# A change to a kernel

A Trainium2 kernel in raw Bass. Each change is traced through the code before it is run; then its result is given, and at the end why.

## The kernel

This version passes the check below. Parts that the changes do not touch are left out, as marked.

~~~python
import numpy as np
import concourse.bass as bass
from concourse import mybir
from contextlib import ExitStack
F32, BF16, I32 = mybir.dt.float32, mybir.dt.bfloat16, mybir.dt.int32
ALU, ACT, AX = mybir.AluOpType, mybir.ActivationFunctionType, mybir.AxisListType
P = 128
def build_program(nc, x, src, dst, edge_weight, Ws, bs, aw, ab, Wq, Wk, Wv, Wo, bo, ln1_g, ln1_b, W1, b1, W2, b2,
                  ln2_g, ln2_b, W_fx, b_fx, W_x, b_x, W_slice, b_slice, W_q, W_k, W_v, W_out, b_out,
                  temperature, out):
    N, D = x.shape
    NE = src.shape[0]
    HG, _, DG = Ws.shape
    DEPTH, FF = b1.shape
    HM = 8
    DH = D // HM
    HF = temperature.shape[1]
    DF = W_slice.shape[0]
    G = W_slice.shape[1]
    SL = HF * G
    PAIRS = HF // 2
    R = 125
    NT = N // R
    assert NT * R == N and DF == 64 and G == 64 and DH == 32 and D == 256 and FF == 1024
    GT = 4
    groups = [(t, min(GT, NT - t)) for t in range(0, NT, GT)]
    NGR = len(groups)
    KC = D // P
    FB = FF // P
# ... lines 30 to 32 left out
    LAST = DEPTH - 1
    tiles = lambda s: groups[s][1]
    cols_of = lambda s: groups[s][1] * R
    pairs = lambda s: groups[s][1] // 2
# ... lines 37 to 42 left out
    BLK, HB = TE * P, TH * P
    NB = -(-((NE + NT * (HB - 1)) // HB) // 2)
    NH = 2 * NB
    SLOTS = NB * TE
# ... lines 47 to 51 left out
    COUNT_STEP = 4 + NT // 2 + 3
    HALF_STEPS = NT // 4 + 1
    SORT_STEPS = COUNT_STEP + 1 + 2 * HALF_STEPS
    stages = []
    def put(us, stage, *at):
        stages.append(((stage, *at), us))
    def feed_forward_up(l, s):
# ... lines 59 to 107 stand in the diff
    for k in range(SORT_STEPS):
        beside.append((at, ("sort", k)))
        at += 16.0 if at < mixed else 7.5
        if k == COUNT_STEP + HALF_STEPS:
            sorted_half = at
# ... lines 113 to 127 stand in the diff
    order += [item for _, item in beside]
    for s in range(NGR + 1):
        if s < NGR:
            order.append(("slice_logits", s))
        if s + 1 < NGR:
            order.append(("join", s + 1))
        if s >= 1:
            order.append(("slice_sums", s - 1))
        if s < NGR:
            order.append(("slice_norm", s))
# ... lines 138 to 149 stand in the diff
    for item in [("setup",), *order]:
        a_at[item], v_at[item] = na, nv
        na += A_FILLS[item[0]](*item[1:]) if item[0] in A_FILLS else 0
        nv += V_FILLS[item[0]](*item[1:]) if item[0] in V_FILLS else 0
        nv += item == ("sort", COUNT_STEP)
# ... lines 155 to 166 left out
    with ctx:
        sb = lambda name, shape, dt=F32: ctx.enter_context(nc.sbuf_tensor(name, shape, dt))
        sem = lambda name: ctx.enter_context(nc.semaphore(name))
# ... lines 170 to 182 left out
        NLN = DEPTH * KC
# ... lines 184 to 191 left out
        h2b = sb("h2", [R, GT * D])
        hT1 = sb("hT1", [P, KC * GT * R])
        hT2 = sb("hT2", [P, KC * GT * R])
        qn = sb("qn", [R, GT * D])
        ekT = sb("ekT", [P, KC * GT * R])
        ek = sb("ek", [R, GT * D])
        qT_out = sb("qT_out", [P, KC * GT * R])
        qT_in = sb("qT_in", [P, KC * GT * R])
        gT = sb("gT", [P, FB * GT * R])
# ... lines 201 to 210 left out
        qst = sb("qst", [P, 32])
        kst = sb("kst", [P, 32])
# ... lines 213 to 221 left out
        col_ln = lambda kind, l, c: cols[:, kind * NLN + l * KC + c:kind * NLN + l * KC + c + 1]
        col_b1 = lambda l, f: cols[:, 4 * NLN + l * FB + f:4 * NLN + l * FB + f + 1]
        bias_rows = lambda at, n: bias3[:, at:at + n]
        bc = lambda ap, shape: ap.to_broadcast(shape)
        by_tile = lambda ap: ap.rearrange("p (t n) -> p t n", n=D)
# ... lines 227 to 229 left out
        by_chunk = lambda ap: ap.rearrange("p (c n) -> p c n", c=KC)
        q_rows = lambda s: by_chunk(q_d[s])[:, :, 0:cols_of(s)]
        weights = lambda l: Wqkv[l % 2][:, :].rearrange("p (c n) -> p c n", c=KC)
# ... lines 233 to 290 left out
        whole, rest = SLOTS // P, SLOTS % P
# ... lines 292 to 328 left out
        d_cols, d_wf, d_bias, d_ws = sem("d_cols"), sem("d_wf"), sem("d_bias"), sem("d_wslice")
        d_flat, d_flatout, d_flatin = sem("d_flat"), sem("d_flatout"), sem("d_flatin")
        d_wls, d_wls_in = sem("d_wls"), sem("d_wls_in")
        d_edges, d_blank, d_rec, d_recload = sem("d_edges"), sem("d_rec_init"), sem("d_rec"), sem("d_recload")
        d_rows, d_rowsin = sem("d_rows"), [sem(f"d_rowsin{i}") for i in range(4)]
        d_tid, d_tidload = sem("d_tid"), sem("d_tidload")
        d_wqkv = [sem("d_wqkv0"), sem("d_wqkv1")]
# ... lines 336 to 342 stand in the diff
        d_out = [sem(f"d_out{i}") for i in range(3)]
        a_full, a_done, v_full, v_done = sem("a_full"), sem("a_done"), sem("v_full"), sem("v_done")
        e_full, e_done = [sem(f"e_full{i}") for i in range(2)], [sem(f"e_done{i}") for i in range(2)]
        p_step, p_const, x_norm, blank_set, thr_set = (sem("p_step"), sem("p_const"), sem("x_norm"), sem("blank_set"),
                                                       sem("thr_set"))
        v_step, v_const, x_stat = sem("v_step"), sem("v_const"), sem("x_stat")
        wf_set, bias_set, bx_set = sem("wf_set"), sem("bias_set"), sem("bx_set")
        flat_set, h1_set, h2_set, asf_set = sem("flat_set"), sem("h1_set"), sem("h2_set"), sem("asf_set")
        q_set, k_diff, k_bias, kh_set = sem("q_set"), sem("k_diff"), sem("k_bias"), sem("kh_set")
        cnt_set, tid_set, pos_set = sem("cnt_set"), sem("tid_set"), sem("pos_set")
        oh_set, ohT_set, sc_set, p_set = sem("oh_set"), sem("ohT_set"), sem("sc_set"), sem("p_set")
        as_set, ew_set, tot_set, join_set, sw_set, wbd_zero = sem("as_set"), sem("ew_set"), sem("tot_set"), sem("join_set"), sem("sw_set"), sem("wbd_zero")
        lg_set, pbd_set = sem("lg_set"), sem("pbd_set")
        q_exp, k_alpha, w_relu, w_exp, sw_exp, lg_exp = (sem("q_exp"), sem("k_alpha"), sem("w_relu"), sem("w_exp"),
                                                         sem("sw_exp"), sem("lg_exp"))
        nth = lambda p, s: NGR * p + s + 1
        use = lambda p, s: NGR * p + s
        x_loaded = lambda p, s: (d_x[use(p, s) % 3], 16 * (use(p, s) // 3 + 1))
        x_stored = lambda p, s: (d_xst[use(p, s) % 3], 16 * (use(p, s) // 3 + 1))
        x_of = lambda p, s: xs[use(p, s) % 3]
# ... lines 363 to 372 stand in the diff
        weight_parts = lambda j: ew_d[:, TE * j:TE * (j + 1), :].rearrange("k t p -> k (t p)")
        rows_in = lambda j: (d_rowsin[j % 4], 32 * (j // 4 + 1))
        block = ctx.enter_context(nc.Block())
        @block.sync
        def _(e):
            def load_x(p, s, source):
                slot, _ = x_loaded(p, s)
# ... lines 380 to 388 left out
            def store_x(p, s, d):
                slot, _ = x_stored(p, s)
# ... lines 391 to 398 left out
            def fetch_x(l, s):
                e.wait_ge(*x_stored(l, s))
                load_x(l + 1, s, x_d[l % 2])
# ... lines 402 to 444 left out
            for stage, *at in order:
# ... lines 446 to 454 left out
                elif stage == "feats":
                    s, = at
                    e.wait_ge(a_done, a_end("feats", s))
                    e.dma_start(node_rows(table_d, s), fv[:, 0:tiles(s), 0:ROW]).then_inc(d_table, 16)
                    e.wait_ge(x_norm, s + 1)
                    store_x(0, s, x_d[0])
# ... lines 461 to 469 stand in the diff
                elif stage == "sort" and at[0] == 0:
# ... lines 471 to 488 left out
                elif stage == "rows":
                    e.wait_ge(a_done, a_end("rows"))
# ... lines 491 to 496 left out
                elif stage == "finish":
                    l, = at
                    if l == LAST:
                        e.wait_ge(a_done, a_end("finish", LAST))
                        e.wait_ge(d_wls, 16)
                        e.dma_start(wls, wls_d).then_inc(d_wls_in, 16)
# ... lines 503 to 526 stand in the diff
                elif stage == "total":
                    s, = at
                    e.wait_ge(tot_set, s + 1)
                    store_x(DEPTH, s, x_d[DEPTH % 2])
# ... lines 531 to 534 left out
                elif stage == "join" and 1 <= at[0] < NGR - 1:
                    s, = at
                    e.wait_ge(*x_stored(DEPTH, s + 1))
                    load_x(DEPTH + 1, s + 1, x_d[DEPTH % 2])
                elif stage == "slice_sums":
                    s, = at
                    e.wait_ge(a_done, a_end("slice_sums", s))
                    e.dma_start(by_pair(sw_d[s])[:, :, 0:cols_of(s)], by_pair(swT)[:, :, 0:cols_of(s)])\
                        .then_inc(d_sw, 16)
# ... lines 544 to 550 stand in the diff
                    for j, a in enumerate((W_q, W_k, W_v)):
# ... lines 552 to 556 left out
                elif stage == "output":
                    s, = at
                    e.wait_ge(v_done, v_end("output", s))
                    e.dma_start(node_rows(out, s), tiles_of(x_of(DEPTH + 2, s), s)).then_inc(d_out[use(DEPTH + 2, s) % 3], 16)
# ... lines 561 to 565 left out
        def _(e):
            steps = 0
            def step(instruction):
                nonlocal steps
                instruction.then_inc(p_step, 1)
                steps += 1
                e.wait_ge(p_step, steps)
            def normalise(s):
                X, stats = by_tile(x_of(0, s)[:, :]), st_x[s % 2]
                e.wait_ge(x_stat, s + 1)
                for i in range(tiles(s)):
                    o = e.tensor_scalar(X[:, i, :], X[:, i, :], stats[0:R, 32 + 2 * i:33 + 2 * i],
                                        stats[0:R, 56 + i:57 + i], ALU.subtract, ALU.mult)
                o.then_inc(x_norm, 1)
# ... lines 580 to 622 left out
        def _(e):
            def full(n):
                e.wait_ge(a_full, n + 1)
                return bank_a[n % NA]
            def evict(n, to, of, func=ACT.Copy, **k):
                e.activation(to, of, func, **k).then_inc(a_done, 1)
            def transposed(n, to, nt, affine=None):
                for c in range(KC):
                    b = full(n + c)
                    o = to[:, c * GT * R:c * GT * R + nt * R]
                    if affine:
                        evict(n + c, o, b[:, 0:nt * R], ACT.Identity, scale=affine[0](c), bias=affine[1](c))
                    else:
# ... lines 636 to 649 stand in the diff
            b = full(n)
            evict(n, cols[:, 0:NCOL], b[:, 0:NCOL])
            for q in range(PAIRS):
                b = full(n + 1 + q)
                evict(n + 1 + q, wxT[:, q, :], b[:, 0:D])
            for item in order:
# ... lines 656 to 659 left out
                elif stage == "feats":
                    s, = at
                    if s:
                        e.wait_ge(d_table, 16 * s)
                        e.wait_ge(asf_set, s)
                    for i in range(tiles(s)):
                        b = full(n + i)
# ... lines 667 to 689 stand in the diff
                    if s:
                        e.wait_ge(k_diff, (NGR - 1) * l + s)
                        e.activation(kstate["al"], kstate["al"], ACT.Exp, scale=SCALE_MIX).then_inc(k_alpha, 1)
                    e.wait_ge(k_bias, nth(l, s))
                    for c in range(KC):
# ... lines 695 to 708 stand in the diff
                    l, = at
                    for k in range(KC):
                        b = full(n + k)
                        evict(n + k, khT[:, k * D:(k + 1) * D], b[:, 0:D], ACT.Identity, scale=col_ln(0, l, k),
                              bias=col_ln(1, l, k))
                    b = full(n + KC)
# ... lines 715 to 775 left out
        def _(e):
            steps = 0
            def step(instruction):
                nonlocal steps
                instruction.then_inc(v_step, 1)
                steps += 1
                e.wait_ge(v_step, steps)
            def full(n):
                e.wait_ge(v_full, n + 1)
                return bank_v[n % NV]
# ... lines 786 to 805 left out
            def normalise(X, to, nt):
                step(statistics(X, nt, st))
                for i in range(nt):
                    o = e.tensor_scalar(to[:, i, :], X[:, i, :], st[0:R, 32 + 2 * i:33 + 2 * i],
                                        st[0:R, 56 + i:57 + i], ALU.subtract, ALU.mult)
                return o
# ... lines 812 to 979 left out
            for item in order:
# ... lines 981 to 986 left out
                elif stage == "feats":
                    s, = at
                    X, to = by_tile(x_of(0, s)[:, :]), by_tile(h1_of(0, s)[:, :])
# ... lines 990 to 997 left out
                elif stage == "keys":
# ... lines 999 to 1007 left out
                    else:
                        step(e.tensor_tensor(mg, mg, m, ALU.max))
                        e.tensor_tensor(al, m, mg, ALU.subtract).then_inc(k_diff, 1)
                        e.wait_ge(k_diff, (NGR - 1) * l + s)
# ... lines 1012 to 1025 stand in the diff
                    else:
# ... lines 1027 to 1040 stand in the diff
                    else:
                        for c in range(KC):
                            o = e.scalar_tensor_tensor(kh[:, c * D:(c + 1) * D], kh[:, c * D:(c + 1) * D],
                                                       kstate["al"][:, c:c + 1], b[:, c * D:(c + 1) * D], ALU.mult,
                                                       ALU.add)
                        o.then_inc(v_done, 1)
                elif stage == "finish":
                    l, = at
                    rs = kst[:, 12:14]
                    step(e.reciprocal(rs, kstate["s"]))
                    for c in range(KC):
                        o = e.tensor_scalar(kh[:, c * D:(c + 1) * D], kh[:, c * D:(c + 1) * D], rs[:, c:c + 1], None,
                                            ALU.mult)
                    o.then_inc(kh_set, 1)
                    b = full(n)
                    for c in range(KC):
# ... lines 1057 to 1077 stand in the diff
                elif stage == "edges":
                    a3 = as3[:, :].rearrange("p (t k h) -> p t k h", k=3, h=HG)
                    for k in range(3):
                        step(e.tensor_copy(a3[:, :, k, :], bc(awe[:, :].unsqueeze(1), [P, NT, HG])))
                        if k < 2:
                            step(e.tensor_tensor(awe[:, :], awe[:, :], a3[:, 0, k, :], ALU.subtract))
# ... lines 1084 to 1103 left out
                elif stage == "edge":
# ... lines 1105 to 1136 left out
                    if 3 <= k <= NB + 2:
                        row_at = [e.value_load(tids[0:1, i:i + 1], min_val=0, max_val=(NT - 1) * ROW)
                                  for i in (2 * (k - 3), 2 * (k - 3) + 1)]
                elif stage == "total":
# ... lines 1141 to 1147 stand in the diff
                    t0, nt = groups[s]
                    a = accv[:, t0 * ROW:(t0 + nt) * ROW].rearrange("p (t n) -> p t n", n=ROW)
                    gr = grs[:, 0:nt * HG].rearrange("p (t h) -> p t h", h=HG)
                    if s == 0:
                        e.wait_ge(e_done[1], NB)
# ... lines 1153 to 1156 left out
                    e.wait_ge(*x_loaded(DEPTH + 1, s))
                    e.tensor_tensor(x1, x1, tiles_of(x_of(DEPTH + 1, s), s), ALU.add).then_inc(join_set, 1)
                    e.wait_ge(join_set, s + 1)
                    normalise(x1, by_tile(h3[s % 3][:, :]), nt).then_inc(h1_set, 1)
                elif stage == "slice_logits":
                    s, = at
                    sa = sws[s % 2][:, 0:tiles(s) * SL].rearrange("p (h g) -> p h g", g=G)
                    for i in range(tiles(s)):
                        b = full(n + i)
                        bv = b[0:R, :].rearrange("p (h g) -> p h g", g=G)
                        mx = gsts[s % 2][:, i * HF:(i + 1) * HF]
# ... lines 1168 to 1187 left out
                elif stage == "tokens":
# ... lines 1189 to 1205 left out
                    bv, lv, pv = by_pair(b[:, 0:PAIRS * P]), by_pair(lg), by_pair(pbd)
# ... lines 1207 to 1221 left out
                elif stage == "output":
                    s, = at
                    t0 = groups[s][0]
                    X = x_of(DEPTH + 2, s)
# ... lines 1226 to 1233 left out
        def _(e):
# ... lines 1235 to 1238 left out
            def into_v(n):
                if n >= NV:
                    e.wait_ge(v_done, n - NV + 1)
                return bank_v[n % NV]
            def transposed(n, X, nt):
                for c in range(KC):
                    b = into_a(n + c)
                    for i in range(nt):
                        o = e.transpose(b[:, i * R:(i + 1) * R], X[:, i, c * P:(c + 1) * P], ident[0:R, 0:R])
                    o.then_inc(a_full, 1)
            e.wait_ge(p_const, 1)
            e.wait_ge(d_cols, 96)
            na, nv = a_at[("setup",)], v_at[("setup",)]
# ... lines 1252 to 1267 left out
            for item in order:
                stage, *at = item
                na, nv = a_at[item], v_at[item]
# ... lines 1271 to 1282 left out
                elif stage == "feats":
                    s, = at
                    hv = by_chunk(hT2[:, :])
# ... lines 1286 to 1288 left out
                    for i in range(tiles(s)):
                        b = into_a(na + i)
                        for k in range(KC):
                            if i == 0:
                                e.wait_ge(a_done, a_at[("x_t", s)] + k + 1)
                            e.matmul(b[0:R, 0:WF], hv[:, k, i * R:(i + 1) * R], Wf[:, k, :], start=k == 0, stop=False)
# ... lines 1295 to 1313 stand in the diff
                        b = into_a(na + c)
                        for k in range(KC):
                            if c == 0:
                                e.wait_ge(a_done, a_at[("h1_t", l, s)] + k + 1)
# ... lines 1318 to 1324 stand in the diff
                    for i in range(tiles(s)):
                        if i % 2 == 0:
                            b = into_a(na + i // 2)
                        for c in range(KC):
                            o = e.transpose(b[0:R, i % 2 * D + c * P:i % 2 * D + (c + 1) * P],
# ... lines 1330 to 1340 stand in the diff
                            o = e.matmul(b[:, c * D:(c + 1) * D], ek[:, a:a + P], h1[:, i * D:(i + 1) * D],
                                         start=i == 0, stop=i == tiles(s) - 1)
                    o.then_inc(v_full, 1)
                elif stage == "finish":
                    l, = at
                    W = weights(l)
# ... lines 1347 to 1354 left out
                    for c in range(KC):
                        for k in range(KC):
                            if c == 0:
                                e.wait_ge(a_done, na + k + 1)
                            o = e.matmul(b[:, c * P:(c + 1) * P], W[:, k, 2 * D + c * P:2 * D + (c + 1) * P],
                                         khT[:, k * D + c * P:k * D + (c + 1) * P], start=k == 0, stop=k == KC - 1)
                    o.then_inc(v_full, 1)
                    b = into_a(na + KC)
                    e.wait_ge(d_wo, 16 * (l + 1))
                    e.wait_ge(v_done, nv + 1)
                    if l == 0:
                        e.wait_ge(d_flatin, 16)
                    for c in range(KC):
                        to = b[:, c * D:(c + 1) * D]
                        e.matmul(to, ctxT[:, c * P:(c + 1) * P], Wo_sb[:, c * D:(c + 1) * D], start=True, stop=False)
# ... lines 1370 to 1389 stand in the diff
                    if s == 0 and f == 0:
                        e.wait_ge(d_w1, 16 * (l + 1))
                    b = into_a(na)
                    for k in range(KC):
                        if f == 0:
                            e.wait_ge(a_done, a_at[("h2_t", l, s)] + k + 1)
# ... lines 1396 to 1416 stand in the diff
                    b = into_v(nv)
                    e.matmul(b[0:ER, 0:NT], tri[0:ER, 0:ER], cnt, start=True, stop=True)
                    e.matmul(b[0:ER, 64:64 + NT], ones[0:ER, 0:ER], cnt, start=True, stop=True).then_inc(v_full, 1)
# ... lines 1420 to 1458 left out
                elif stage == "slice_logits":
                    s, = at
                    hv = by_chunk(hT1[:, :])
# ... lines 1462 to 1472 left out
                elif stage == "slice_sums":
                    s, = at
                    h1, nt = h3[s % 3], tiles(s)
# ... lines 1476 to 1569 left out
def kernel(**inputs):
# ... lines 1571 to 1574 left out
    for name in _INS:
        a = np.ascontiguousarray(inputs[name])
        arrays[f"in_{name}"] = a
        args.append(nc.dram_tensor(f"in_{name}", a.shape, mybir.dt.from_np(a.dtype), kind="ExternalInput").ap())
# ... lines 1579 to 1582 left out
~~~

## The check

Each version is built for the chip and then run in the instruction-level simulator with its race detector on. The run must end, and the outputs must be finite and agree with the reference within bounds. A version can fail by a data race, a semaphore race, a deadlock, NaN or inf, wrong values, a read of memory that it has not written, or a refusal by the build. The simulator fills memory that was never written with NaN and refuses most reads of bytes that still belong to an earlier tile.

## Change 1, to the kernel above

~~~diff
--- before.py
+++ after.py
@@ -59,49 +59,88 @@
         put(1.05 * tiles(s) / GT, "h2_t", l, s)
         for f in range(FB):
             put(1.7 * tiles(s) / GT, "up", l, s, f)
-    def feed_forward_down(l, s):
-        for i in range(tiles(s)):
-            put(3.5, "down", l, s, i)
-    def project(l, s):
+    def feed_forward_down(l, s, i):
+        for h in range(2):
+            put(1.75, "down", l, s, i, h)
+    def attend(l, s, i):
+        put(1.8, "attend", l, s, i)
+    def keys(l, s):
         put(1.05 * tiles(s) / GT, "h1_t", l, s)
         put(3.5 * tiles(s) / GT, "keys", l, s)
-        put(3.6 * tiles(s) / GT, "queries", l, s)
+    def queries(l, s):
+        for i in range(pairs(s)):
+            put(1.8, "queries", l, s, i)
+    def turn(stage, l, s):
+        put(1.05 * tiles(s) / GT, stage, l, s)
+    def context(l, s):
+        put(3.7 * tiles(s) / GT, "context", l, s)
     now = lambda: sum(us for _, us in stages)
-    for s in range(NGR + 2):
-        if s < NGR:
-            put(1.05, "x_t", s)
+    END, PRE = NGR - 1, NGR - 2
+    def last_groups(l):
+        queries(l, PRE)
+        context(l, PRE)
+        keys(l, END)
+        put(0.0, "q_norm", l, PRE)
+        queries(l, END)
+        turn("q_t", l, PRE)
+        turn("ek_t", l, END)
+        context(l, END)
+        put(12.0, "finish", l)
+        put(0.0, "q_norm", l, END)
+        turn("q_t", l, END)
+    for s in range(NGR):
+        put(1.05, "x_t", s)
         if s >= 2:
-            put(5.6, "context", 0, s - 2)
-        if 1 <= s <= NGR:
-            project(0, s - 1)
-        if s < NGR:
-            put(4.6, "feats", s)
+            turn("ek_t", 0, s - 2)
+        if s >= 1:
+            put(1.05, "h1_t", 0, s - 1)
+        if s >= 2:
+            context(0, s - 2)
+        if s >= 1:
+            put(3.5, "keys", 0, s - 1)
+        if s >= 2:
+            turn("q_t", 0, s - 2)
+        if 1 <= s <= PRE:
+            queries(0, s - 1)
+        put(1.15 * tiles(s), "feats", s)
+        if 1 <= s <= PRE:
+            put(0.0, "q_norm", 0, s - 1)
     mixed = now()
-    for l in range(LAST):
-        put(12.0, "finish", l)
-        for s in range(NGR + 2):
-            if s < NGR:
-                put(3.6 * tiles(s) / GT, "attend", l, s)
-            if s >= 2 and s != NGR:
-                put(5.6, "context", l + 1, s - 2)
-            if 1 <= s <= NGR:
-                feed_forward_down(l, s - 1)
-                put(0.0, "h1", l, s - 1)
-            if s == NGR:
-                put(5.6, "context", l + 1, s - 2)
+    turn("ek_t", 0, PRE)
+    last_groups(0)
+    for l in range(DEPTH):
+        for s in range(2):
+            for i in range(pairs(s)):
+                attend(l, s, i)
+            put(0.0, "ln2", l, s) if s == 0 else None
+        feed_forward_up(l, 0)
+        put(0.0, "ln2", l, 1)
+        for s in range(1, NGR + 1):
+            if 2 <= s < NGR:
+                attend(l, s, 0)
+                if l < LAST:
+                    put(0.0, "q_norm", l + 1, s - 2)
+                    turn("ek_t", l + 1, s - 2)
+                for i in range(1, pairs(s)):
+                    attend(l, s, i)
+                put(0.0, "ln2", l, s)
+                if l < LAST:
+                    context(l + 1, s - 2)
+            for i in range(tiles(s - 1)):
+                feed_forward_down(l, s - 1, i)
+                if i == 0 and 2 <= s < NGR and l < LAST:
+                    turn("q_t", l + 1, s - 2)
+                if i == 0 and s == NGR and l < LAST:
+                    turn("ek_t", l + 1, PRE)
+            put(0.0, "h1" if l < LAST else "total", *((l, s - 1) if l < LAST else (s - 1,)))
             if s < NGR:
                 feed_forward_up(l, s)
-            if 1 <= s <= NGR:
-                project(l + 1, s - 1)
-    put(12.0, "finish", LAST)
-    for s in range(NGR + 1):
-        if s < NGR:
-            put(3.6 * tiles(s) / GT, "attend", LAST, s)
-        if s >= 1:
-            feed_forward_down(LAST, s - 1)
-            put(0.0, "total", s - 1)
-        if s < NGR:
-            feed_forward_up(LAST, s)
+                if l < LAST:
+                    keys(l + 1, s - 1)
+                    if s < END:
+                        queries(l + 1, s - 1)
+        if l < LAST:
+            last_groups(l + 1)
     added = now()
     beside = []
     at = 20.0
@@ -113,15 +152,34 @@
     edges_at = sorted_half + 1.45 * EC + 10.0
     beside.append((edges_at, ("edges",)))
     beside.append((edges_at + 25.0, ("rows",)))
-    apart = (added - edges_at - 65.0) / (NB + 4)
+    OTHERS_US = {"context": lambda l, s: 0.9, "keys": lambda l, s: 2.2 * tiles(s) / GT, "queries": lambda *a: 1.4,
+                 "q_norm": lambda l, s: 3.0 * tiles(s) / GT, "attend": lambda *a: 0.7, "up": lambda *a: 0.5,
+                 "ln2": lambda l, s: 4.5 * tiles(s) / GT, "down": lambda *a: 0.2, "finish": lambda l: 12.0,
+                 "h1": lambda l, s: 4.5 * tiles(s) / GT, "total": lambda s: 1.2 * tiles(s) / GT}
+    spare, most, at, room = [], 0.0, 0.0, 0.0
+    for item, us in stages:
+        inside = edges_at + 45.0 <= at <= added - 20.0
+        spare.append(most if inside else None)
+        at += us
+        if inside:
+            room += us - (OTHERS_US[item[0]](*item[1:]) if item[0] in OTHERS_US else 0.0)
+            most = max(most, room)
+    apart = most / (NB + 4)
+    blocks = []
     for k in range(NB + 4):
-        beside.append((edges_at + 45.0 + k * apart, ("edge", k)))
+        blocks.append((k * apart, ("edge", k)))
         if 2 <= k <= NB + 1:
-            beside.append((edges_at + 45.0 + (k + 0.5) * apart, ("edge_exp", k)))
+            blocks.append(((k + 0.5) * apart, ("edge_exp", k)))
     beside.append((added - 6.0, ("join", 0)))
     order, at = [], 0.0
-    for item, us in stages:
-        while beside and beside[0][0] <= at:
+    for (item, us), free in zip(stages, spare):
+        while blocks and free is not None and blocks[0][0] <= free:
+            order.append(blocks.pop(0)[1])
+        whole = item[0] != "down" or item[3:] == (0, 0) or item[3] % 2 == 0 and item[4] == 0
+        while beside and beside[0][0] <= at and (whole or beside[0][1] != ("sort", COUNT_STEP)):
+            if beside[0][1] == ("join", 0):
+                order += [block for _, block in blocks]
+                blocks = []
             order.append(beside.pop(0)[1])
         order.append(item)
         at += us
@@ -138,12 +196,12 @@
     order.append(("tokens",))
     for s in range(NGR):
         order.append(("output", s))
-    A_FILLS = {"setup": lambda *a: 1 + PAIRS, "x_t": lambda *a: KC, "context": lambda l, s: pairs(s) + KC,
+    A_FILLS = {"setup": lambda *a: 1 + PAIRS, "x_t": lambda *a: KC, "ek_t": lambda l, s: pairs(s), "q_t": lambda *a: KC,
                "h1_t": lambda *a: KC, "keys": lambda *a: KC, "feats": lambda s: tiles(s), "finish": lambda *a: KC + 1,
                "h2_t": lambda *a: KC, "up": lambda *a: 1, "rows": lambda: 2 * -(-RC // 4), "slice_logits": lambda *a: KC,
                "slice_sums": lambda *a: PAIRS, "tokens": lambda: PAIRS + 6 + PAIRS // 2}
-    V_FILLS = {"setup": lambda *a: PAIRS, "context": lambda *a: 1, "queries": lambda l, s: pairs(s),
-               "attend": lambda l, s: pairs(s), "down": lambda l, s, i: i % 2, "finish": lambda *a: 1,
+    V_FILLS = {"setup": lambda *a: PAIRS, "context": lambda *a: 1, "queries": lambda *a: 1, "attend": lambda *a: 1,
+               "down": lambda l, s, i, h: i % 2 * h, "finish": lambda *a: 1,
                "slice_logits": lambda s: tiles(s), "slice_sums": lambda *a: PAIRS // 2,
                "tokens": lambda: PAIRS + 1, "output": lambda s: pairs(s)}
     a_at, v_at, na, nv = {}, {}, 0, 0
@@ -336,7 +394,7 @@
         d_wo, d_w1, d_w2 = sem("d_wo"), sem("d_w1"), sem("d_w2")
         d_x = [sem(f"d_x{i}") for i in range(3)]
         d_xst = [sem(f"d_xst{i}") for i in range(3)]
-        d_table, d_q, d_qin = sem("d_table"), sem("d_q"), [sem(f"d_qin{i}") for i in range(2)]
+        d_table, d_q, d_qin = sem("d_table"), sem("d_q"), [sem(f"d_qin{i}") for i in range(3)]
         d_g = [sem(f"d_gather{i}") for i in range(4)]
         d_xo, d_sw, d_swin = sem("d_xo"), sem("d_sw"), [sem(f"d_swin{i}") for i in range(NSW)]
         d_wfx, d_wout, d_bfx, d_wbd = sem("d_wfx"), sem("d_wout"), sem("d_bfx"), sem("d_wbd")
@@ -363,10 +421,17 @@
         h1_of = lambda p, s: h1b[use(p, s) % 2]
         a_end = lambda *item: a_at[item] + A_FILLS[item[0]](*item[1:])
         v_end = lambda *item: v_at[item] + V_FILLS[item[0]](*item[1:])
+        attend_end = lambda l, s: v_end("attend", l, s, pairs(s) - 1)
+        queries_end = lambda l, s: v_end("queries", l, s, pairs(s) - 1)
+        down_end = lambda l, s: v_end("down", l, s, tiles(s) - 1, 1)
         q_stored = lambda l, s: 16 * nth(l, s)
-        qT_of = lambda l, s: qT_out if l == LAST and s % 2 else qT_in
-        q_loaded = lambda l, s: (d_qin[0], 16 * nth(l, s)) if l < LAST else \
-            (d_qin[s % 2], 16 * (s // 2 + 1 + (s + 1) % 2 * NGR * LAST))
+        q_home = lambda l, s: 1 if s == 1 else 2 if l == LAST and s % 2 else 0
+        qT_of = lambda l, s: (qT_in, hT1, qT_out)[q_home(l, s)]
+        q_loads = [(l, s) for l in range(DEPTH) for s in range(NGR)]
+        q_loaded = lambda l, s: (d_qin[q_home(l, s)], 16 * sum(q_home(*g) == q_home(l, s)
+                                                              for g in q_loads[:q_loads.index((l, s)) + 1]))
+        h1T_of = lambda s: hT2 if s == END else hT1
+        qn_of = lambda s: gT[0:R, 2000:2000 + GT * D] if s == END else qn
         gathered = lambda j: (d_g[j % 4], 16 * TE * (j // 4 + 1))
         sc_of = lambda j: esc[:, j % 2 * TE * HG:(j % 2 + 1) * TE * HG]
         row_numbers = lambda j: rows_d[TE * j:TE * (j + 1), :].rearrange("t p -> (t p)").partition_broadcast(R)
@@ -461,9 +526,10 @@
                     if s == NGR - 1:
                         load_rows(d_w2, W2_sb[:, :], W2[0], FB)
                         fetch_x(0, 0)
-                elif stage == "context":
-                    l, s = at
-                    e.wait_ge(a_done, a_end("context", l, s))
+                        fetch_x(0, 1)
+                elif stage == "q_t":
+                    l, s = at
+                    e.wait_ge(a_done, a_end("q_t", l, s))
                     if l:
                         e.wait_ge(*q_loaded(l - 1, s))
                     e.dma_start(q_rows(s), by_chunk(qT_out[:, :])[:, :, 0:cols_of(s)]).then_inc(d_q, 16)
@@ -503,24 +569,23 @@
                         load_xo(0)
                 elif stage == "h2_t" and at[1] == 0:
                     l, _ = at
-                    fetch_x(l, 1)
                     if l < LAST:
                         e.wait_ge(a_done, a_end("finish", l))
                         load_rows(d_wo, Wo_sb[:, :], Wo[l + 1], KC)
                         if l:
                             load_qkv(l + 1)
-                elif stage == "down" and at[2] == 0:
-                    l, s, _ = at
+                elif stage == "down" and at[2:] == [0, 0]:
+                    l, s = at[:2]
                     if s + 2 < NGR:
                         fetch_x(l, s + 2)
-                    elif s + 2 == NGR and l < LAST:
-                        fetch_x(l + 1, 0)
                     elif l < LAST:
+                        fetch_x(l + 1, s + 2 - NGR)
+                    if s == END and l < LAST:
                         e.wait_ge(a_done, a_end("up", l, NGR - 1, FB - 1))
                         load_rows(d_w1, W1_sb[:, :], W1[l + 1], KC)
                 elif stage == "h1":
                     l, s = at
-                    e.wait_ge(v_done, v_end("down", l, s, tiles(s) - 1))
+                    e.wait_ge(v_done, down_end(l, s))
                     store_x(l + 1, s, x_d[(l + 1) % 2])
                     if s == NGR - 1:
                         load_rows(d_w2, W2_sb[:, :], W2[l + 1], FB)
@@ -544,7 +609,7 @@
                 elif stage == "tokens":
                     e.wait_ge(a_done, a_end("up", LAST, NGR - 1, FB - 1))
                     load_rows(d_wfx, W1_sb[:, 0:KC * SL], W_fx, KC)
-                    e.wait_ge(v_done, v_end("down", LAST, NGR - 1, tiles(NGR - 1) - 1))
+                    e.wait_ge(v_done, down_end(LAST, NGR - 1))
                     load_rows(d_wout, W2_sb[:, 0:PAIRS * D], W_out, PAIRS)
                     e.dma_start(bfx, b_fx.partition_broadcast(P)).then_inc(d_bfx, 16)
                     e.wait_ge(wbd_zero, 1)
@@ -636,14 +701,16 @@
                         evict(n + c, o, b[:, 0:nt * R])
             def fetch_q(l, s):
                 e.wait_ge(d_q, q_stored(l, s))
-                if (l, s) == (LAST, 1):
-                    e.wait_ge(d_q, q_stored(LAST, NGR - 1))
-                elif l == LAST and s > 1:
-                    e.wait_ge(v_done, v_end("attend", l, s - 2))
+                if s == 1:
+                    e.wait_ge(v_done, queries_end(l, PRE))
+                elif (l, s) == (LAST, 3):
+                    e.wait_ge(d_q, q_stored(LAST, END))
+                elif s == 2:
+                    e.wait_ge(v_done, attend_end(l, 0))
                 elif s:
-                    e.wait_ge(v_done, v_end("attend", l, s - 1))
+                    e.wait_ge(v_done, attend_end(l, s - 2 if l == LAST else s - 1))
                 elif l:
-                    e.wait_ge(v_done, v_end("attend", l - 1, NGR - 1))
+                    e.wait_ge(v_done, attend_end(l - 1, END))
                 e.dma_start(by_chunk(qT_of(l, s)[:, :])[:, :, 0:cols_of(s)], q_rows(s))\
                     .then_inc(q_loaded(l, s)[0], 16)
             n = a_at[("setup",)]
@@ -667,23 +734,26 @@
                         evict(n + i, fv[:, i, :], b[0:R, 0:WF])
                 elif stage == "h1_t":
                     l, s = at
-                    transposed(n, hT1, tiles(s), (lambda c: col_ln(0, l, c), lambda c: col_ln(1, l, c)))
-                elif stage == "down" and at[2] == 0:
-                    l, s, _ = at
-                    if l < LAST and s + 2 <= NGR:
-                        fetch_q(*((l, s + 2) if s + 2 < NGR else (l + 1, 0)))
-                    elif l == LAST and s + 3 < NGR:
+                    transposed(n, h1T_of(s), tiles(s), (lambda c: col_ln(0, l, c), lambda c: col_ln(1, l, c)))
+                    if s == END:
+                        fetch_q(l, 1)
+                elif stage == "down" and at[2:] == [0, 0]:
+                    l, s = at[:2]
+                    if l < LAST and 1 <= s <= PRE:
+                        fetch_q(*((l, s + 2) if s < PRE else (l + 1, 0)))
+                    elif l == LAST and 1 <= s and s + 3 < NGR:
                         fetch_q(l, s + 3)
                 elif stage == "h2_t":
                     l, s = at
                     if s == 0:
-                        for k in (1,) if l < LAST else (1, 2):
-                            fetch_q(l, k)
+                        fetch_q(l, 2)
+                        if l == LAST:
+                            fetch_q(l, 3)
                     transposed(n, hT2, tiles(s), (lambda c: col_ln(2, l, c), lambda c: col_ln(3, l, c)))
-                elif stage == "queries":
-                    l, s = at
-                    o = qn[:, 0:tiles(s) * D]
-                    e.wait_ge(v_done, v_end("queries", l, s))
+                elif stage == "queries" and at[2] == pairs(at[1]) - 1:
+                    l, s, _ = at
+                    o = qn_of(s)[:, 0:tiles(s) * D]
+                    e.wait_ge(v_done, queries_end(l, s))
                     e.activation(o, o, ACT.Exp, scale=SCALE_MIX).then_inc(q_exp, 1)
                 elif stage == "keys":
                     l, s = at
@@ -695,14 +765,16 @@
                         b = full(n + c)
                         evict(n + c, ekT[:, c * GT * R:c * GT * R + cols_of(s)], b[:, 0:cols_of(s)], ACT.Exp,
                               bias=kstate["nb"][:, c:c + 1], scale=SCALE_MIX, accum_out=kstate["sg"][:, c:c + 1])
-                elif stage == "context":
+                elif stage == "ek_t":
                     l, s = at
                     for i in range(pairs(s)):
                         b = full(n + i)
                         evict(n + i, ek[:, 2 * i * D:(2 * i + 2) * D], b[0:R, :])
+                elif stage == "q_t":
+                    l, s = at
                     if nth(l, s) > 1:
                         e.wait_ge(d_q, 16 * (nth(l, s) - 1))
-                    transposed(n + pairs(s), qT_out, tiles(s))
+                    transposed(n, qT_out, tiles(s))
                     if (l, s) == (0, 4):
                         fetch_q(0, 0)
                 elif stage == "finish":
@@ -1012,14 +1084,25 @@
                         step(e.tensor_copy(m, mg))
                     e.tensor_scalar(kstate["nb"], m, -SCALE_MIX, None, ALU.mult).then_inc(k_bias, 1)
                 elif stage == "queries":
-                    l, s = at
-                    for i in range(pairs(s)):
-                        b = full(n + i)
-                        bv = b[0:R, :].rearrange("p (a d) -> p a d", d=DH)
-                        mx = qst[0:R, 2 * i * HM:(2 * i + 2) * HM]
-                        step(e.tensor_reduce(mx, bv, AX.X, ALU.max))
-                        e.tensor_tensor(qn[:, 2 * i * D:(2 * i + 2) * D].rearrange("p (a d) -> p a d", d=DH), bv,
-                                        bc(mx.unsqueeze(2), [R, 2 * HM, DH]), ALU.subtract).then_inc(v_done, 1)
+                    l, s, i = at
+                    b = full(n)
+                    bv = b[0:R, :].rearrange("p (a d) -> p a d", d=DH)
+                    mx = qst[0:R, 2 * i * HM:(2 * i + 2) * HM]
+                    if i == 0 and nth(l, s) > 1:
+                        e.wait_ge(q_set, nth(l, s) - 1)
+                    step(e.tensor_reduce(mx, bv, AX.X, ALU.max))
+                    e.tensor_tensor(qn_of(s)[:, 2 * i * D:(2 * i + 2) * D].rearrange("p (a d) -> p a d", d=DH), bv,
+                                    bc(mx.unsqueeze(2), [R, 2 * HM, DH]), ALU.subtract).then_inc(v_done, 1)
+                elif stage == "q_norm":
+                    l, s = at
+                    qa = qn_of(s)[:, 0:tiles(s) * D].rearrange("p (a d) -> p a d", d=DH)
+                    sm = qst[0:R, 0:tiles(s) * HM]
+                    e.wait_ge(q_exp, nth(l, s))
+                    step(e.tensor_reduce(sm, qa, AX.X, ALU.add))
+                    step(e.reciprocal(sm, sm))
+                    e.tensor_tensor(qa, qa, bc(sm.unsqueeze(2), [R, tiles(s) * HM, DH]), ALU.mult).then_inc(q_set, 1)
+                elif stage == "context":
+                    l, s = at
                     e.wait_ge(a_done, a_end("keys", l, s))
                     if s == 0:
                         e.tensor_copy(kstate["s"], kstate["sg"])
@@ -1027,14 +1110,6 @@
                         e.wait_ge(k_alpha, (NGR - 1) * l + s)
                         step(e.tensor_tensor(kstate["s"], kstate["s"], kstate["al"], ALU.mult))
                         e.tensor_tensor(kstate["s"], kstate["s"], kstate["sg"], ALU.add)
-                    qa = qn[:, 0:tiles(s) * D].rearrange("p (a d) -> p a d", d=DH)
-                    sm = qst[0:R, 0:tiles(s) * HM]
-                    e.wait_ge(q_exp, nth(l, s))
-                    step(e.tensor_reduce(sm, qa, AX.X, ALU.add))
-                    step(e.reciprocal(sm, sm))
-                    e.tensor_tensor(qa, qa, bc(sm.unsqueeze(2), [R, tiles(s) * HM, DH]), ALU.mult).then_inc(q_set, 1)
-                elif stage == "context":
-                    l, s = at
                     b = full(n)
                     if s == 0:
                         e.tensor_copy(kh[:, :], b[:, :]).then_inc(v_done, 1)
@@ -1057,21 +1132,24 @@
                         o = e.tensor_tensor(ctxT[:, c * P:(c + 1) * P], b[:, c * P:(c + 1) * P], bd32[:, :], ALU.mult)
                     o.then_inc(v_done, 1)
                 elif stage == "attend":
-                    l, s = at
-                    X = x_of(l + 1, s)
-                    e.wait_ge(*x_loaded(l + 1, s))
-                    for i in range(pairs(s)):
-                        b, xa = full(n + i), X[:, 2 * i * D:(2 * i + 2) * D]
-                        e.tensor_tensor(xa, b[0:R, :], xa, ALU.add).then_inc(v_done, 1)
-                    e.wait_ge(v_done, v_end("attend", l, s))
-                    normalise(by_tile(X[:, :]), by_tile(h2b[:, :]), tiles(s)).then_inc(h2_set, 1)
-                elif stage == "down" and at[2] % 2:
                     l, s, i = at
+                    if i == 0:
+                        e.wait_ge(*x_loaded(l + 1, s))
+                    b, xa = full(n), x_of(l + 1, s)[:, 2 * i * D:(2 * i + 2) * D]
+                    e.tensor_tensor(xa, b[0:R, :], xa, ALU.add).then_inc(v_done, 1)
+                elif stage == "ln2":
+                    l, s = at
+                    if s == 1:
+                        e.wait_ge(a_done, a_end("h2_t", l, 0))
+                    e.wait_ge(v_done, attend_end(l, s))
+                    normalise(by_tile(x_of(l + 1, s)[:, :]), by_tile(h2b[:, :]), tiles(s)).then_inc(h2_set, 1)
+                elif stage == "down" and at[2] % 2 and at[3]:
+                    l, s, i, _ = at
                     b, xa = full(n), x_of(l + 1, s)[:, (i - 1) * D:(i + 1) * D]
                     e.tensor_tensor(xa, b[0:R, :], xa, ALU.add).then_inc(v_done, 1)
                 elif stage == "h1":
                     l, s = at
-                    e.wait_ge(v_done, v_end("down", l, s, tiles(s) - 1))
+                    e.wait_ge(v_done, down_end(l, s))
                     normalise(by_tile(x_of(l + 1, s)[:, :]), by_tile(h1_of(l + 1, s)[:, :]), tiles(s)).then_inc(h1_set, 1)
                 elif stage == "sort":
                     sort_step(at[0])
@@ -1141,7 +1219,7 @@
                     s, = at
                     X, ov = tiles_of(x_of(DEPTH, s), s), tiles_of(xo, s)
                     e.wait_ge(d_xo, 16 * (s + 1))
-                    e.wait_ge(v_done, v_end("down", LAST, s, tiles(s) - 1))
+                    e.wait_ge(v_done, down_end(LAST, s))
                     e.tensor_tensor(X, X, ov, ALU.add).then_inc(tot_set, 1)
                 elif stage == "join":
                     s, = at
@@ -1295,19 +1373,17 @@
                         e.matmul(b[0:R, 0:WF], ones3[:, 0:R], bias_rows(BFEAT, WF), start=False, stop=True)\
                             .then_inc(a_full, 1)
                 elif stage == "queries":
-                    l, s = at
-                    W, hv = weights(l), by_chunk(hT1[:, :])
-                    for i in range(tiles(s)):
-                        if i % 2 == 0:
-                            b = into_v(nv + i // 2)
+                    l, s, p = at
+                    W, hv = weights(l), by_chunk(h1T_of(s)[:, :])
+                    b = into_v(nv)
+                    for i in (2 * p, 2 * p + 1):
                         for k in range(KC):
                             o = e.matmul(b[0:R, i % 2 * D:(i % 2 + 1) * D], hv[:, k, i * R:(i + 1) * R], W[:, k, 0:D],
                                          start=k == 0, stop=k == KC - 1)
-                        if i % 2:
-                            o.then_inc(v_full, 1)
+                    o.then_inc(v_full, 1)
                 elif stage == "keys":
                     l, s = at
-                    W, hv, n = weights(l), by_chunk(hT1[:, :]), cols_of(s)
+                    W, hv, n = weights(l), by_chunk(h1T_of(s)[:, :]), cols_of(s)
                     if s == 0:
                         e.wait_ge(d_wqkv[l % 2], 48 * (l // 2 + 1))
                     for c in range(KC):
@@ -1318,7 +1394,7 @@
                             o = e.matmul(b[:, 0:n], W[:, k, D + c * P:D + (c + 1) * P], hv[:, k, 0:n], start=k == 0,
                                          stop=k == KC - 1)
                         o.then_inc(a_full, 1)
-                elif stage == "context":
+                elif stage == "ek_t":
                     l, s = at
                     kv = by_chunk(ekT[:, :])
                     e.wait_ge(a_done, a_end("keys", l, s))
@@ -1330,11 +1406,15 @@
                                             kv[:, c, i * R:(i + 1) * R], ident[:, :])
                         if i % 2:
                             o.then_inc(a_full, 1)
+                elif stage == "q_t":
+                    l, s = at
                     e.wait_ge(q_set, nth(l, s))
-                    transposed(na + pairs(s), by_tile(qn[:, :]), tiles(s))
+                    transposed(na, by_tile(qn_of(s)), tiles(s))
+                elif stage == "context":
+                    l, s = at
                     h1 = h1_of(l, s)
                     b = into_v(nv)
-                    e.wait_ge(a_done, na + pairs(s))
+                    e.wait_ge(a_done, a_end("ek_t", l, s))
                     for c in range(KC):
                         for i in range(tiles(s)):
                             a = i * D + c * P
@@ -1370,20 +1450,18 @@
                         o = e.matmul(to, eighth3[:, :], bias_rows(BO + l * D, D), start=False, stop=True)
                     o.then_inc(a_full, 1)
                 elif stage == "attend":
-                    l, s = at
+                    l, s, p = at
                     qv = by_chunk(qT_of(l, s)[:, :])
                     if s == 0:
                         e.wait_ge(a_done, a_end("finish", l))
                     e.wait_ge(*q_loaded(l, s))
-                    for i in range(tiles(s)):
-                        if i % 2 == 0:
-                            b = into_v(nv + i // 2)
+                    b = into_v(nv)
+                    for i in (2 * p, 2 * p + 1):
                         to = b[0:R, i % 2 * D:(i % 2 + 1) * D]
                         for k in range(KC):
                             o = e.matmul(to, qv[:, k, i * R:(i + 1) * R], M_sb[:, k * D:(k + 1) * D], start=k == 0,
                                          stop=k == KC - 1)
-                        if i % 2:
-                            o.then_inc(v_full, 1)
+                    o.then_inc(v_full, 1)
                 elif stage == "up":
                     l, s, f = at
                     W, hv, n = W1_sb[:, :].rearrange("p (c n) -> p c n", c=KC), by_chunk(hT2[:, :]), cols_of(s)
@@ -1396,21 +1474,21 @@
                         o = e.matmul(b[:, 0:n], W[:, k, f * P:(f + 1) * P], hv[:, k, 0:n], start=k == 0, stop=k == KC - 1)
                     o.then_inc(a_full, 1)
                 elif stage == "down":
-                    l, s, i = at
+                    l, s, i, h = at
                     gv = gT[:, :].rearrange("p (f n) -> p f n", f=FB)
-                    if i == 0:
+                    if i == 0 and h == 0:
                         e.wait_ge(a_done, a_end("up", l, s, FB - 1))
                         if s == 0:
                             e.wait_ge(d_w2, 16 * (l + 1))
-                    if i % 2 == 0:
+                    if i % 2 == 0 and h == 0:
                         b = into_v(nv)
                         both = bias_rows(B2 + l * D, D).unsqueeze(1).to_broadcast([3, 2, D])
                         e.matmul(b[0:R, :].rearrange("p (j n) -> p j n", j=2), ones3[:, 0:R], both, start=True, stop=False)
                     b = bank_v[nv % NV]
-                    for f in range(FB):
+                    for f in range(h * FB // 2, (h + 1) * FB // 2):
                         o = e.matmul(b[0:R, i % 2 * D:(i % 2 + 1) * D], gv[:, f, i * R:(i + 1) * R],
                                      W2_sb[:, f * D:(f + 1) * D], start=False, stop=f == FB - 1 and i % 2 == 1)
-                    if i % 2:
+                    if i % 2 and h:
                         o.then_inc(v_full, 1)
                 elif stage == "sort" and at[0] == COUNT_STEP:
                     e.wait_ge(cnt_set, 1)
~~~

### Trace

1. Hunks in order.
 - Schedule: "queries" and "attend" are split per pair and "down" per half. "context" is split into ek_t, q_t and context. q_norm and ln2 become stages, and `last_groups` is new.
 - Side work: `apart`, `blocks` and `whole` place sort and edge work.
 - Fills: A_FILLS and V_FILLS follow the split.
 - Names: d_qin has three semaphores. `q_home` adds hT1 for s=1. `h1T_of(END)` is hT2, and `qn_of(END)` is gT columns 2000:3024.
 - Sync: q stores move to q_t, and the fetch_x calls move.
 - ScalarE: the fetch_q waits and places change, h1_t changes target, and the evictions are split.
 - VectorE: queries waits q_set, q_norm is separate, and the update of `kstate["s"]` moves from keys to context. attend and ln2 are split.
 - TensorE: loops are per pair or half, with reads of the new homes.

2. Fills. "attend" gives one V fill per pair, and TensorE calls `into_v(nv)` once per pair with one `v_full`. "down" gives `i % 2 * h`, so a fill is counted at (1,1) and (3,1). TensorE opens the bank at (0,0) or (2,0) and uses `bank_v[nv % NV]` afterwards with nv unchanged. The q_t and ek_t put between down tiles use only A fills. The counts agree.

3. Can a side item take a V fill inside an open down pair? `whole` covers down items, but a q_t after tile 0 also satisfies `item[0] != "down"`. The COUNT_STEP sort could be put there only if its time falls exactly at that point. The step times depend on sizes not printed, so this stays a possibility.

4. Home of q, s=1. `fetch_q(l, 1)` runs at h1_t(l, END), after `e.wait_ge(v_done, queries_end(l, PRE))`. The last reader of hT1 is queries(l, PRE), first in `last_groups`, and keys(l, END) reads hT2. attend(l, 1) then reads hT1. The next write is h1_t(l+1, 0), whose eviction waits for a_full from transposes behind that attend on TensorE, where matmuls complete in program order. Ordered.

5. Homes 0 and 2. For l < LAST the home-0 loads are s=0,2,3,... Group 2 waits attend_end(l,0), group 3 waits attend_end(l,2), and the next layer's 0 waits attend_end(l,END). Each awaited attend needed the preceding load, so no two loads share a semaphore in flight. For LAST, (LAST,3) waits for q_stored(LAST, END), which frees qT_out, and (LAST,4) waits attend_end(LAST,2). `q_loaded` counts loads in the same order. Values match.

6. d_q. q_t on ScalarE waits `16 * (nth(l, s) - 1)` before overwriting qT_out, so one store is out at a time. Sync waits q_loaded(l-1, s) before rewriting DRAM. No cycle appears: (l-1, s) was loaded for an attend earlier in order.

7. gT as qn. queries(l, END) on VectorE waits for its v_full, and the down matmuls reading gT precede it on TensorE. The first new writer is up(l, 0, f), whose eviction follows the q_t transposes. Between them, q_exp and q_set order exp, q_norm and transpose. Columns 2000 to 3024 fit in 4000. Whether early side work borrows gT is in left-out lines.

8. qst and qn. queries i=0 waits `q_set >= nth - 1`. Is that q_norm earlier on VectorE? q_norm(l+1, s-2) is in iteration s before queries(l+1, s-1), and in `last_groups` q_norm(PRE) comes before queries(END). Yes. qn reuse is covered because q_t(s-2) precedes the next queries matmuls on TensorE.

9. ek, ekT, h1. ek_t(s-2) precedes keys(s-1) in every part of the order, and ek_t(l+1, PRE) sits in the down of END. The h1 buffer written for (l+1, s-1) last held (l+1, s-3), and its context ran in iteration s-1. For (l+1, 0) the predecessor is (l, PRE), also done. h2b for s=1 is closed by `e.wait_ge(a_done, a_end("h2_t", l, 0))`, and for s >= 2 by the attend fills.

10. x slots. fetch_x(l+1, 1) at down(l, END) reuses the slot of pass l+1, group PRE, whose store_x is at the earlier h1(l, PRE). fetch_x(l+1, 0) follows h1(l, PRE-1). load_x's own waits are left out, but no cycle shows.

11. `kstate["s"]`. Formerly keys did `e.tensor_tensor(kstate["s"], kstate["s"], kstate["sg"], ALU.add)`, followed by `step(e.tensor_reduce(sm, ...))` and `step(e.reciprocal(sm, sm))` in the same stage. Those steps waited on v_step behind the add, so the sum had landed well before finish. Now the add is in context.

12. The last trip, context(l, END), on VectorE: `step(... mult)`, then the add with no increment, then `b = full(n)`, then two scalar_tensor_tensor on kh, the second incrementing v_done. `last_groups` puts finish next; q_norm(END), with its steps, comes only after finish. finish begins `step(e.reciprocal(rs, kstate["s"]))`.

13. Is anything waited between the add and that read? `full(n)` waits v_full of the context matmul. TensorE issues that after ek_t and `into_v(nv)`, which waits a v_done value from a fill NV back, incremented before the add. No VectorE increment later than the add is awaited. The v_done of context(END) is not waited by VectorE before the reciprocal.

14. Does program order suffice? The Trainium skill's Vector engine page says DRAIN does not make a same-engine read-after-write safe without a semaphore, though on silicon an intervening op removed the staleness. Here the two kh operations intervene, so values would likely be right, yet no semaphore orders write and read. The printed VectorE code elsewhere puts a step or a wait on its own count before such reads, for example `e.wait_ge(v_done, attend_end(l, s))` before normalise.

15. Could side work rescue it? A sort step or edge block between context(END) and finish might hold a step. Placement depends on times, and it would have to happen in every layer. The kh read in finish is itself safe, since the reciprocal's step waits behind the kh writes. For middle groups, the next context's read of s is behind steps of keys and queries. Only the last group is exposed.

16. Weighing. The hand-offs of hT1, hT2, gT, q and x all close. The unordered read-after-write on `kstate["s"]` between context(l, END) and finish is met first, in layer 0 or in the first layer with no side item between. The sort placement of step 3 is only possible. The forecast is that the race detector reports a data race; the doubt is whether it accepts same-engine order with operations between.

Verdict before the run: it fails with a data race (chance of passing: 36 in 100).

### Result

The version failed with a data race.

~~~text
RaceCondition: Single-core race (core 0)
READ(kst) without proper synchronization with prior op WRITE(kst) which is DVE instruction #1990, but this READ is only synchronized with DVE instructions through #1989.
Prior Instruction I-14116 : DVE TensorTensor wait:S[v_step]>=1237 out=[dt.float32@kst_set+8:[[32, 128], [1, 2]]] in=[dt.float32@kst_set+8:[[32, 128], [1, 2]], dt.float32@kst_set+10:[[32, 128], [1, 2]]] op=AluOpType.add 
Current Instruction I-14120 : DVE Reciprocal out=[dt.float32@kst_set+12:[[32, 128], [1, 2]]] in=[dt.float32@kst_set+8:[[32, 128], [1, 2]]]  update:S[v_step]++1
~~~

## Trying a fix

Steps 12 and 13 found it: DVE #1990, I-14116, is the `ALU.add` into `kst_set+8`; I-14120 is finish's reciprocal, ordered only through #1989. `step` at the producer gives the add its own awaited increment. Steps in later keys already cover the `tensor_copy` branch.

~~~diff
--- before.py
+++ after.py
@@ -1110,5 +1110,5 @@
                         e.wait_ge(k_alpha, (NGR - 1) * l + s)
                         step(e.tensor_tensor(kstate["s"], kstate["s"], kstate["al"], ALU.mult))
-                        e.tensor_tensor(kstate["s"], kstate["s"], kstate["sg"], ALU.add)
+                        step(e.tensor_tensor(kstate["s"], kstate["s"], kstate["sg"], ALU.add))
                     b = full(n)
                     if s == 0:
~~~

`step` makes VectorE wait for the add's own `v_step` increment, so the reciprocal in finish is ordered behind the sum in every layer. The count is kept by `steps`, and the wait depends only on VectorE's own instruction, so no cycle or bank-fill shift arises. The remaining risk is a second fault hidden by the first, in the new homes of q, the x slots or the left-out side work; the printed hand-offs appear closed. Chance of passing: 80 in 100.

The patched version passed the check.

The pass confirms that `step` on the `ALU.add` orders the sum before finish reads it, and that no second fault shows under the check; the patched version was not run on a chip. The patch cures the fault and keeps the split. In middle groups the added wait is redundant, since later steps already covered the add. A `v_done` wait before finish's reciprocal would confine the wait to the last group.

## Why change 1 failed

The rule comes from the race detector's message: a same-engine read needs a wait or an explicit drain that covers the write itself, and a wait on an earlier instruction does not reach it. Before the change the stepped reduction that followed the add in "queries" gave that cover.

On the chip, the Trainium skill's Vector engine page says one intervening DVE op removed the measured staleness, and two kh operations intervene here. A wrong value is therefore not expected, though that is a measurement, and the page says AWS's compiler treats such a read as needing a semaphore.

The trace in hindsight. The forecast was right. Steps 12 and 13 decided it.

Steps 1 and 11 name the wrong stage: in the diff the update of `kstate["s"]` stood in VectorE's "queries" branch, after the queries loop, and not in "keys". The argument of step 11 holds for "queries".

Step 4 is false for one layer: "The next write is h1_t(l+1, 0)". For l = LAST no such stage exists. "slice_logits" reads `by_chunk(hT1[:, :])`, and the lines that refill it there are left out.

The result settles the doubt in step 16: on VectorE, the detector does not accept same-engine order with operations between this write and its read. It also settles step 15, since no side item rescued this instance.

The possible COUNT_STEP placement inside an open down pair, step 3, is also in the patched version, so it did no harm at these sizes. Step 3 is false in "only if its time falls exactly at that point": `whole` holds the sort back at (0, 1), so a due time anywhere within tile 0's two halves would put it before the q_t. Step 7 left early side use of gT to unprinted lines.

To carry over. When a VectorE update without its own increment moves to another stage, list the stepped instructions that used to stand between it and each reader. Then check the last trip, where the next stage reads it at once, for a wait on the increment of the write itself or of a later VectorE compute instruction, or for an explicit drain.
